# A change to a kernel

A Trainium2 kernel in raw Bass. Each change is traced through the code before it is run; then its result is given, and at the end why.

## The inputs

From the reference program:

~~~python
kernel_name = 'mk_adaln_attn_ffn_d1_seqx_r8_e214e0'
~~~

The reference program's inputs, by name, type and shape:

~~~text
x: float32 [8, 128, 512]
itok_B_0_7: int32 [8]
itok_B_0_23: int32 [8]
L0_cond_W: float32 [512, 512]
L0_cond_Wr: float32 [8, 512]
L0_cond_A: float32 [8, 16, 512]
L0_cond_B: float32 [8, 512, 16]
L0_attn_up_w: float32 [128, 512]
L0_attn_gate_w: float32 [128, 512]
L0_attn_local_point: float32 [128]
L0_attn_local_approx_output: float32 [512, 128]
L0_attn_fuse_weight: float32 [512, 128, 6]
L0_attn_discount_factor: float32 [6]
L0_attn_ffn_gate_w: float32 [1248, 512]
L0_attn_ffn_up_w: float32 [1248, 512]
L0_attn_ffn_down_w: float32 [512, 1248]
L0_cond2_W: float32 [512, 512]
L0_cond2_b: float32 [512]
L0_cond2_lora_As: float32 [32, 512, 16]
L0_cond2_lora_Bs: float32 [32, 16, 512]
L0_ffn_w1: float32 [1376, 512]
L0_ffn_w3: float32 [1376, 512]
L0_ffn_w2: float32 [512, 1376]
L0_ffn_lora_A1: float32 [16, 512]
L0_ffn_lora_B1: float32 [1376, 16]
L0_ffn_lora_A3: float32 [16, 512]
L0_ffn_lora_B3: float32 [1376, 16]
L0_ffn_lora_A2: float32 [16, 1376]
L0_ffn_lora_B2: float32 [512, 16]
~~~

## The kernel

This version passes the check below. Parts that the changes do not touch are left out, as marked.

~~~python
from contextlib import ExitStack
import concourse.bass as bass
from concourse import mybir
ALU = mybir.AluOpType
ACT = mybir.ActivationFunctionType
AX = mybir.AxisListType
F32 = mybir.dt.float32
F32R = mybir.dt.float32r
I32 = mybir.dt.int32
BF16 = mybir.dt.bfloat16
P = 128
BATCH, SEQ, D = 8, 128, 512
# ... lines 13 to 16 left out
KC = D // P
EXPERTS, RANK = 8, 16
# ... lines 19 to 28 left out
P_CB = P_CA + 1
P_UP = P_CB + 1
P_GATE = P_UP + 1
P_AP = P_GATE + 1
P_FFN = P_AP + 1 + ORDERS
PHASES = (((0, 5), (5, 5)), ((0, 6), (6, 5)))
CLASSIC = (0, 2)
RING = 4
WARM = 39
KS = 96
LO_A = slice(64, 96)
LO_B = slice(32, 64)
SU_LOADS = 6
S2_B = 3 * D
KB = TILES * RANK
TOP, BOTTOM = slice(0, KB), slice(KB, 2 * KB)
S_WR = 0
S_LP = S_WR + KC * EXPERTS
S_B2 = S_LP + 1
S_DISC = S_B2 + KC
S_REV = S_DISC + ORDERS
S_IOTA = S_REV + EXPERTS
S_MASK = S_IOTA + EXPERTS
S_ID = S_MASK + TILES
S_COLS = S_ID + P
FIRST = ([("x", 0, 0), ("w", 0, 0)] + [("x", 0, c) for c in range(1, KC)]
         + [("w", 0, 1), ("x", 1, 0), ("x", 1, 1), ("w", 0, 2), ("x", 1, 2), ("x", 1, 3), ("w", 0, 3)])
OUTPUTS = ([(0, c, slice(0, N), KC + c) for c in range(KC)] + [(1, c, slice(0, N), c) for c in range(KC - 1)]
           + [(1, KC - 1, slice(0, N // 2), KC - 1), (1, KC - 1, slice(N // 2, N), KC)])
SLOT = [p % RING for p in range(P_FFN)]
P_CHUNK, P_HALF, P_FULL = ([], []), [], []
for _s in range(2):
    for _ph, (_c0, _n) in enumerate(PHASES[_s]):
        for _i in range(_n):
            P_CHUNK[_s].append(len(SLOT))
# ... lines 64 to 70 stand in the diff
    if _s == 0:
        P_S13 = len(SLOT)
        P_S2 = P_S13 + 1
        P_W2 = P_S2 + 4
        SLOT += [3, 0, 1, 2, 3, 0, 1, 2, 3]
PIECES = len(SLOT)
PLANE = 7 * 256
PART1 = (slice(0, 256), slice(1536, 1792))
PART2 = (slice(256, 1792), slice(0, 1536))
RAW1 = (slice(0, 256), slice(2816, 3072))
RAW2 = (slice(512, 2048), slice(1024, 2560))
RAWS = {"A11": (0, 2816), "A21": (256, 2560), "A12": (512, 2304), "A22": (768, 2048)}
SUMS = {"S1": 1024, "S2": 1280, "S3": 1536, "S4": 1792}
OPERAND = {"A11": (0, 1536), "A12": (256, 1280), "A22": (512, 1024),
           "S1": (768, 0), "S2": (1024, 256), "S3": (1280, 512), "S4": (1536, 768)}
B11, B21, B22, T1, T2, T3, T4 = range(7)
B12 = T4
BANK_A, BANK_B, BANK_C, BANK_E = (2, 4), (3, 5), 1, 0
PASS = ((0, 2, 3, 1), (0, 4, 5, 1))
def x_count(h, c):
    return KC * h + c + 1
def place(s, c):
    for ph, (c0, n) in enumerate(PHASES[s]):
        if c0 <= c < c0 + n:
            return ph, c - c0, n
def build(nc, x, ids_b, slot_ids, small, pieces, lora_a, lora_b, stk_up, out):
    with ExitStack() as ctx:
        def sb(name, shape, dt=F32):
            return ctx.enter_context(nc.sbuf_tensor(name, shape, dt))
        def sem(name):
            return ctx.enter_context(nc.semaphore(name))
# ... lines 102 to 108 stand in the diff
        HF2 = [nc.alloc_sbuf_tensor_at(f"HF2{g}", [P, 2, N], F32, offset=G_AT + g * SLOT_BYTES) for g in (5, 7, 9, 11)]
        X = sb("X", [P, HALVES, KC, N])
        WU = sb("WU", [P, 2, 2, PLANE], F32R)
        DW = sb("DW", [P, 2, 2, N], F32R)
        raw = sb("raw", [P, 6, N])
        T = sb("T", [P, 8, N])
        ga_raw = sb("ga_raw", [P, BATCH * KC * RANK])
        sm = sb("sm", [P, S_COLS])
        idb = sb("idb", [P, BATCH], I32)
        idf = sb("idf", [P, BATCH])
        slot_i = sb("slot_i", [1, BATCH], I32)
        slot_f = sb("slot_f", [1, 3, BATCH])
        slot_ok = sb("slot_ok", [1, BATCH], I32)
        WR = sb("WR", [P, KC, 2, EXPERTS], F32R)
        warm = sb("warm", [P, P], BF16)
        unused = sb("unused", [P, 1])
        coef = sb("coef", [P, ORDERS])
        lang = sb("lang", [P, BATCH, EXPERTS])
        S13 = sb("S13", [KS, D], F32R)
        S2 = sb("S2", [KS, 4 * D], F32R)
        SU = sb("SU", [KS, 4 * P], F32R)
        su_raw = sb("su_raw", [KS, 4 * P])
        lg = sb("lg", [P, BATCH, EXPERTS])
        lg2 = sb("lg2", [P, BATCH, EXPERTS])
        eq = sb("eq", [P, 2, BATCH, EXPERTS])
        one1 = sb("one1", [P, BATCH, EXPERTS])
        one2 = sb("one2", [P, BATCH, EXPERTS])
        col = sb("col", [P, 8, BATCH])
        PS = ctx.enter_context(nc.psum_tensor("PS", [P, 8, N], F32))
        PB = [PS[:, i, :] for i in range(8)]
        raw_flat = raw[:].rearrange("p a n -> p (a n)")
        wu_flat = WU[:].rearrange("p a b n -> p (a b n)")
        def wu_at(k):
            return wu_flat[:, k:k + 2 * N].rearrange("p (b n) -> p b n", b=2)
        XS = [[HT[:, T2 + k // 2, k % 2] for k in range(KC)], [G[:, KC + k] for k in range(KC)]]
        CW = [G[:, k] for k in range(KC)]
        CA, CB, UPW, GATEW = G[:, 8], G[:, 9], DW[:, 0], DW[:, 1]
        GATED = [G[:, 10], G[:, 11]]
        APW = [wu_at(2 * N * m) for m in range(ORDERS + 1)]
        TERM = [[G[:, 2 * m + h] if m < ORDERS else DW[:, h] for m in range(ORDERS + 1)] for h in range(HALVES)]
        H = [[HT[:, (B11, B21)[c // 2], c % 2] for c in range(KC)], [HT[:, (B12, B22)[c // 2], c % 2] for c in range(KC)]]
        XS2 = [[HT[:, T1 + k // 2, k % 2] for k in range(KC)], [HT[:, T3, 0], HT[:, T3, 1], G[:, 10], G[:, 11]]]
        W2 = [G[:, 2 * k] for k in range(KC)]
        A2S = G[:, 8]
        B2S = DW
        MASKED = [wu_at(0), wu_at(2 * N)]
        gb_raw = T[:, 6:8, :]
        LT = T[0:2 * EXPERTS, 6:8, :]
        HFQ = [{B11: HF[:, 0, 0:2], B21: HF[:, 0, 2:4], B12: HF[:, 1, 0:2], B22: HF[:, 1, 2:4]},
               {B11: HF2[0][:], B21: HF2[1][:], B12: HF2[2][:], B22: HF2[3][:]}]
        LOGITS, LOWB, GATEST = (0, 2), (1, 6), (2, 0)
        LOGITST = LOGITS[0]
        BASE1 = ((3, 7, 4, 5), (0, 1, 2, 3))
        UPB, GATEB = (4, 6), (5, 7)
        APB = ((0, 1, 2, 3), (4, 5, 6, 7))
# ... lines 164 to 169 stand in the diff
        ids_in = sem("ids_in")
        slots_in = sem("slots_in")
        raw_in = [sem(f"raw_in{s}") for s in range(RING)]
        lora_a_in, lora_b_in = sem("lora_a_in"), sem("lora_b_in")
        su_in = sem("su_in")
        out_done = sem("out_done")
        warm_ready = sem("warm_ready")
        logits_t_done = sem("logits_t_done")
        logits_done = sem("logits_done")
        low_done = sem("low_done")
        gates_t_done = sem("gates_t_done")
        base_done = sem("base_done")
        upgate_done = sem("upgate_done")
        order_done = sem("order_done")
        approx_done = sem("approx_done")
        p1_done, p2_done, p3_done, p4_done = sem("p1_done"), sem("p2_done"), sem("p3_done"), sem("p4_done")
        p5_done, p6_done, p7_done = sem("p5_done"), sem("p6_done"), sem("p7_done")
        classic_done = sem("classic_done")
        half_read = sem("half_read")
        pass_done = sem("pass_done")
        down1_done, down2_done = sem("down1_done"), sem("down2_done")
        merge_done = sem("merge_done")
        hi_first = sem("hi_first")
        stacked_low = sem("stacked_low")
        hi_w = sem("hi_w")
        hi_x = sem("hi_x")
        hi_wr = sem("hi_wr")
        hi_low = sem("hi_low")
        hi_base = sem("hi_base")
        hi_term = sem("hi_term")
        hi_t = sem("hi_t")
        hi_g = sem("hi_g")
        silu = [sem("silu0"), sem("silu1")]
        copied_ab, copied_bc, copied_e = sem("copied_ab"), sem("copied_bc"), sem("copied_e")
        hi_x1 = sem("hi_x1")
# ... lines 205 to 219 left out
        base_ready = sem("base_ready")
# ... lines 221 to 238 left out
        merged = sem("merged")
# ... lines 240 to 243 left out
        def raw_slot(p):
            k = (0, 1, 4, 5)[SLOT[p]]
            return raw[:, k, :]
        def raw_count(p):
            return 16 * SLOT[:p + 1].count(SLOT[p])
        def before_in_slot(p):
            return max(q for q in range(p) if SLOT[q] == SLOT[p])
# ... lines 251 to 261 left out
        def unit(s, c):
            return C1 * s + c
        def merge_of(c):
            return c if c < 6 else 12 + (c - 6)
        MERGE_HALF, MERGE_FULL = 6, 17
        def par(s, c):
            return place(s, c)[1] % 2
        def wu_set(s, c):
            return (par(s, c) + s) % 2
        def wu_prior(s, c):
            ph, i, _ = place(s, c)
            return c - 2 if i >= 2 or place(s, c - 1)[1] % 2 == 1 else (c - 1 if i == 0 else c - 3)
        def g_pair(s, c, part):
            i = place(s, c)[1]
            return G[:, 2 * i:2 * i + 2, part, :]
        def g_of(s, c, h):
            return G[:, 2 * place(s, c)[1] + h]
        def full_w(s, j):
            return DW[:, j] if j < 2 else wu_at(2 * PLANE * (1 - s) + 2 * N * (j - 2))
        block = ctx.enter_context(nc.Block())
        @block.sync
        def _(sp):
            for kind, h, c in FIRST:
                if kind == "x":
                    sp.dma_start(X[:, h, c, :], x[h, c]).then_inc(x_in[h][c], 16)
                else:
                    sp.dma_start(raw_slot(P_CW + c), pieces[P_CW + c]).then_inc(raw_in[SLOT[P_CW + c]], 16)
            for p in range(RING, PIECES):
                sp.wait_ge(w_ready, before_in_slot(p) + 1)
                sp.dma_start(raw_slot(p), pieces[p]).then_inc(raw_in[SLOT[p]], 16)
            for n, (h, c, cols, _) in enumerate(OUTPUTS):
                sp.wait_ge(out_ready, n + 1)
                sp.dma_start(out[h, c, :, cols], X[:, h, c, cols]).then_inc(out_done, 16)
            sp.wait_ge(out_done, 16 * len(OUTPUTS))
        @block.gpsimd
        def _(pool):
# ... lines 298 to 308 stand in the diff
                for row in (b % TILES * RANK, KB + b % TILES * RANK):
                    pool.dma_start(gb_raw[row:row + RANK, b // TILES, :], lora_b[s]).then_inc(lora_b_in, 16)
            for q in range(1, SU_LOADS):
                pool.wait_ge(su_ready, q)
                pool.dma_start(su_raw[:], stk_up[q]).then_inc(su_in, 16)
        @block.scalar
        def _(act):
            def copy(o, i):
                return nc.scalar.activation(o, i, ACT.Copy)
            def x_hi(h, c):
                act.wait_ge(x_in[h][c], 16)
                copy(XS[h][c][:, 0, :], X[:, h, c, :]).then_inc(hi_x, 1)
            def w_hi(p, dst):
                act.wait_ge(raw_in[SLOT[p]], raw_count(p))
                copy(dst[:, 0, :], raw_slot(p)).then_inc(hi_w, 1)
            def gate_low(h):
                act.wait_ge(low_mul, h + 1)
                copy(GATED[h][:, 0, :], T[:, 2 + h, :]).then_inc(hi_low, 1)
            def base_hi(h, c):
                act.wait_ge(base_done, KC * h + c + 1)
                hi = copy(H[h][c][:, 0, :], PB[BASE1[h][c]][:])
                if h == 0:
                    hi = copy(HF[:, 0, c, :], PB[BASE1[h][c]][:])
                hi.then_inc(hi_base, 1)
            act.wait_ge(warm_ready, 1)
            nc.scalar.activation(unused[:], warm[:, 0:1], ACT.Exp)
            for kind, h, c in FIRST:
                if kind == "x":
                    x_hi(h, c)
                elif c:
                    w_hi(P_CW + c, CW[c])
                else:
                    act.wait_ge(raw_in[P_CW], raw_count(P_CW))
                    copy(CW[0][:, 0, 0:P], raw_slot(P_CW)[:, 0:P]).then_inc(hi_first, 1)
                    copy(CW[0][:, 0, P:], raw_slot(P_CW)[:, P:]).then_inc(hi_w, 1)
# ... lines 344 to 363 left out
            for m in range(ORDERS + 1):
                p = P_AP + m
                act.wait_ge(raw_in[SLOT[p]], raw_count(p))
# ... lines 367 to 390 left out
            def part1_hi(s, c, free, n):
                act.wait_ge(free, n)
                p = P_CHUNK[s][c]
                if s == 0:
                    act.wait_ge(raw_in[SLOT[p]], raw_count(p))
                else:
                    act.wait_ge(merged, merge_of(c) + 1)
# ... lines 398 to 404 left out
            def half_hi(s, q):
# ... lines 406 to 408 left out
                if s == 0:
                    act.wait_ge(raw_in[SLOT[p]], raw_count(p))
                else:
                    act.wait_ge(merged, MERGE_HALF + q + 1)
                copy(DW[:, q % 2, 0, :], raw_slot(p)).then_inc(hi_w, 1)
            def full_hi(s, j):
# ... lines 415 to 418 left out
                p = P_FULL[s] + j
                if s == 0:
                    act.wait_ge(raw_in[SLOT[p]], raw_count(p))
                else:
                    act.wait_ge(merged, MERGE_FULL + j + 1)
# ... lines 424 to 433 left out
            def copy_e(s, c):
# ... lines 435 to 437 left out
                copy(T[:, 4, :], PB[BANK_E]).then_inc(copied_e, 1)
            def silu_of(s, c, h, done, n, bank):
                act.wait_ge(done, n)
                if unit(s, c):
                    act.wait_ge(g_mul[h], unit(s, c))
                nc.scalar.activation(T[:, h, :], PB[bank], ACT.Silu).then_inc(silu[h], 1)
# ... lines 444 to 446 left out
            def g_hi(s, c):
                for h in range(HALVES):
                    act.wait_ge(g_mul[h], unit(s, c) + 1)
                copy(g_pair(s, c, 0), T[:, 2:4, :]).then_inc(hi_g, 1)
            def steady(s, c):
                part1_hi(s, c + 1, p4_done, fast(s, wu_prior(s, c + 1)) + 1)
                copy_bc(s, c, g_mul[0], unit(s, c))
# ... lines 454 to 457 left out
                copy_ab(s, c + 1, silu[1], unit(s, c - 1) + 1)
                fast_silu(s, c, 1)
            def su_hi(q):
                act.wait_ge(su_in, 16 * (q + 1))
                if q:
                    act.wait_ge(merge_done, merge_of(2 * q - 1) + 1)
                copy(SU[:], su_raw[:]).then_inc(hi_su, 1)
# ... lines 465 to 517 left out
            act.wait_ge(raw_in[SLOT[P_S13]], raw_count(P_S13))
            copy(S13[:], raw_slot(P_S13)[0:KS]).then_inc(hi_w, 1)
            for k in range(4):
                act.wait_ge(raw_in[SLOT[P_S2 + k]], raw_count(P_S2 + k))
                copy(S2[:, k * D:(k + 1) * D], raw_slot(P_S2 + k)[0:KS]).then_inc(hi_w, 1)
# ... lines 523 to 558 left out
            act.wait_ge(merged, 1)
# ... lines 560 to 567 left out
            act.wait_ge(merged, 2)
# ... lines 569 to 577 left out
            copy_ab(1, 2, g_mul[1], unit(1, 0) + 1)
# ... lines 579 to 584 left out
            copy_bc(1, 2, g_mul[1], unit(1, 1) + 1)
# ... lines 586 to 588 left out
            copy_ab(1, 3, g_mul[0], unit(1, 1) + 1)
# ... lines 590 to 595 left out
            copy_bc(1, 5, g_mul[0], unit(1, 5))
# ... lines 597 to 620 left out
            copy_bc(1, 10, g_mul[0], unit(1, 10))
# ... lines 622 to 631 left out
        def _(dve):
# ... lines 633 to 686 left out
            def base_lo(h, c):
                dve.wait_ge(hi_base, KC * h + c + 1)
                lo(H[h][c][:, 1, :], PB[BASE1[h][c]][:], H[h][c][:, 0, :]).then_inc(base_ready, 1)
# ... lines 690 to 774 left out
            def sums(s, c):
                p = P_CHUNK[s][c]
                if s == 0:
                    for k in range(2):
                        dve.wait_ge(raw_in[SLOT[p + k]], raw_count(p + k))
                else:
                    dve.wait_ge(merged, merge_of(c) + 1)
# ... lines 782 to 788 left out
                V.tensor_tensor(sum_at("S2"), sum_at("S1"), raws(s, c, "A11"), ALU.subtract).then_inc(dve_step, 1)
                dve.wait_ge(dve_step, n + 3)
                V.tensor_tensor(sum_at("S4"), raws(s, c, "A12"), sum_at("S2"), ALU.subtract).then_inc(sums_done, 1)
# ... lines 792 to 802 left out
            def full_lo(s, j):
                w_lo(P_FULL[s] + j, full_w(s, j))
            def add_b(s, c):
                bank = PB[BANK_B[par(s, c)]]
                dve.wait_ge(copied_bc, fast(s, c) + 1)
                dve.wait_ge(copied_e, fast(s, c) + 1)
                V.tensor_tensor(bank, bank, T[:, 4, :], ALU.add).then_inc(added_b, 1)
            def add_d(s, c):
                dve.wait_ge(p7_done, fast(s, c) + 1)
                V.tensor_tensor(T[:, 5, :], PB[BANK_C], T[:, 4, :], ALU.add).then_inc(added_d, 1)
            def mul0(s, c):
                dve.wait_ge(p4_done, fast(s, c) + 1)
                dve.wait_ge(silu[0], unit(s, c) + 1)
                V.tensor_tensor(T[:, 2, :], PB[BANK_C], T[:, 0, :], ALU.mult).then_inc(g_mul[0], 1)
            def mul1(s, c):
                dve.wait_ge(added_d, fast(s, c) + 1)
                dve.wait_ge(silu[1], unit(s, c) + 1)
                V.tensor_tensor(T[:, 3, :], T[:, 5, :], T[:, 1, :], ALU.mult).then_inc(g_mul[1], 1)
            def g_lo(s, c):
                dve.wait_ge(hi_g, unit(s, c) + 1)
                lo(g_pair(s, c, 1), T[:, 2:4, :], g_pair(s, c, 0)).then_inc(g_ready, 1)
            def steady(s, c):
                mul0(s, c - 1)
                if s and c % 2 == 0:
                    su_lo(c // 2 + 1)
                sums(s, c + 1)
                part1_lo(s, c + 1)
                g_lo(s, c - 1)
                add_b(s, c)
                add_d(s, c)
                part2_lo(s, c + 1)
            def pass_add(s, ph):
                for n, bank in enumerate(PASS[ph]):
                    o, h = 2 * ph + n // 2, n % 2
                    dve.wait_ge(pass_done, 8 * s + 4 * ph + n + 1)
                    V.tensor_tensor(X[:, h, o, :], PB[bank], X[:, h, o, :], ALU.add).then_inc(pass_added, 1)
            def su_lo(q):
                dve.wait_ge(hi_su, q + 1)
                V.tensor_tensor(SU[LO_B], su_raw[LO_B], f32(SU[LO_B]), ALU.subtract).then_inc(su_ready, 1)
            def merge_chunk(c):
                p = P_CHUNK[1][c]
                for k in range(2):
                    dve.wait_ge(raw_in[SLOT[p + k]], raw_count(p + k))
                dve.wait_ge(merge_done, merge_of(c) + 1)
                at = 0 if par(1, c) == 0 else 2048
                dst = raw_flat[:, at:at + 2 * N]
                update = PS[:, 6:8, :].rearrange("p b n -> p (b n)")
                V.scalar_tensor_tensor(dst, update, SCALING, dst, ALU.mult, ALU.add).then_inc(merged, 1)
            def merge_piece(p, n, bank):
                dve.wait_ge(raw_in[SLOT[p]], raw_count(p))
                dve.wait_ge(merge_done, n + 1)
                V.scalar_tensor_tensor(raw_slot(p), PB[bank], SCALING, raw_slot(p), ALU.mult, ALU.add).then_inc(merged, 1)
# ... lines 855 to 861 stand in the diff
            steps[0] += 2
            q1 = HFQ[0]
            dve.wait_ge(dve_step, steps[0])
            t_add(q1[B11], q1[B12], q1[B11])
            t_add(T[:, 6:8, :], q1[B22], q1[B12])
            dve.wait_ge(t_made, 1)
            t_add(q1[B22], q1[B22], q1[B11])
            dve.wait_ge(t_made, 3)
            t_add(q1[B21], q1[B21], q1[B22])
            t_lo(T1, q1[B11], 1)
            dve.wait_ge(t_made, 4)
            t_lo(T4, q1[B21], 2)
            t_lo(T2, q1[B22], 3)
            t_lo(T3, T[:, 6:8, :], 4)
            sums(0, 0)
            part1_lo(0, 0)
            part2_lo(0, 0)
            for h in range(HALVES):
                for c in range(KC):
                    dve.wait_ge(approx_done, KC * h + c + 1)
                    V.tensor_tensor(X[:, h, c, :], PB[APB[h][c]][:], X[:, h, c, :], ALU.add).then_inc(res_added, 1)
            sums(0, 1)
            part1_lo(0, 1)
            add_b(0, 0)
            add_d(0, 0)
            part2_lo(0, 1)
            mul1(0, 0)
            for c in range(1, 4):
                steady(0, c)
                mul1(0, c)
            mul0(0, 3)
            half_lo(0, 0)
            g_lo(0, 3)
            add_b(0, 4)
            add_d(0, 4)
# ... lines 897 to 899 left out
            g_lo(0, 4)
# ... lines 901 to 910 left out
            add_b(0, 5)
            add_d(0, 5)
# ... lines 913 to 919 left out
            g_lo(0, 8)
            add_b(0, 9)
            full_lo(0, 1)
            add_d(0, 9)
# ... lines 924 to 926 left out
            g_lo(0, 9)
# ... lines 928 to 931 left out
            for k in range(4):
                dve.wait_ge(hi_w, P_S2 + k + 1)
                rows, cols = LO_A if k < 3 else LO_B, slice(k * D, (k + 1) * D)
                V.tensor_tensor(S2[rows, cols], raw_slot(P_S2 + k)[rows], f32(S2[rows, cols]), ALU.subtract).then_inc(w_ready, 1)
# ... lines 936 to 961 left out
            def base2_lo(h, c):
                dve.wait_ge(hi_base, KC * (HALVES + h) + c + 1)
                lo(H[h][c][:, 1, :], q2[((B11, B21), (B12, B22))[h][c // 2]][:, c % 2, :], H[h][c][:, 0, :]).then_inc(base_ready, 1)
# ... lines 965 to 970 left out
            def classic_mul(c, h):
                dve.wait_ge(classic_done, 4 * c + 2 * h + 2)
                dve.wait_ge(silu[h], unit(1, c) + 1)
# ... lines 974 to 983 left out
            dve.wait_ge(base_ready, 4 * KC)
# ... lines 985 to 1000 left out
            g_lo(1, 0)
            sums(1, 2)
            part1_lo(1, 2)
            t_lo(T3, q2[B12], 7)
            classic_mul(1, 0)
            part2_lo(1, 2)
            merge_chunk(3)
            classic_mul(1, 1)
            dve.wait_ge(t_made, 8)
            t_lo(T4, q2[B21], 8)
            g_lo(1, 1)
            su_lo(2)
            sums(1, 3)
            part1_lo(1, 3)
            add_b(1, 2)
            add_d(1, 2)
            part2_lo(1, 3)
            merge_chunk(4)
            mul1(1, 2)
            for c in range(3, 5):
                steady(1, c)
                if c == 3:
                    merge_chunk(5)
                else:
                    merge_half(0)
                mul1(1, c)
            mul0(1, 4)
            half_lo(1, 0)
            g_lo(1, 4)
            add_b(1, 5)
            merge_half(1)
            add_d(1, 5)
            half_lo(1, 1)
            mul1(1, 5)
            mul0(1, 5)
            g_lo(1, 5)
            merge_half(2)
# ... lines 1038 to 1045 stand in the diff
            merge_chunk(6)
            sums(1, 6)
            part1_lo(1, 6)
            part2_lo(1, 6)
            merge_chunk(7)
            pass_add(1, 1)
            su_lo(4)
            sums(1, 7)
            part1_lo(1, 7)
            add_b(1, 6)
            add_d(1, 6)
            part2_lo(1, 7)
            merge_chunk(8)
            mul1(1, 6)
            for c in range(7, 10):
                steady(1, c)
                if c < 9:
# ... lines 1063 to 1079 stand in the diff
            g_lo(1, 10)
            merge_full(4)
            full_lo(1, 4)
            for n, (h, c, cols, bank) in enumerate(OUTPUTS):
                dve.wait_ge(down2_done, n + 1)
                V.tensor_tensor(X[:, h, c, cols], PB[bank][:, cols], X[:, h, c, cols], ALU.add).then_inc(out_ready, 1)
        @block.tensor
        def _(pe):
            def product(o, w, xx, cols, start, stop):
                pe.matmul(o, w[:, 1, cols], xx[:, 0, :], start=start, stop=False)
                pe.matmul(o, w[:, 0, cols], xx[:, 1, :], start=False, stop=False)
                return pe.matmul(o, w[:, 0, cols], xx[:, 0, :], start=False, stop=stop)
            def chunk(k):
                return slice(k * P, (k + 1) * P)
            def logits(h, k):
                bank, xk = PB[LOGITS[h]], XS[h][k]
                if k:
                    pe.matmul(bank[0:EXPERTS, :], WR[:, k, 0, :], xk[:, 1, :], start=False, stop=False,
                              skip_group_check=True)
                mm = pe.matmul(bank[0:2 * EXPERTS, :], WR[:, k, :, :].rearrange("p a e -> p (a e)"), xk[:, 0, :],
                               start=(k == 0), stop=(k == KC - 1))
                if k == 0:
                    pe.matmul(bank[0:EXPERTS, :], WR[:, k, 0, :], xk[:, 1, :], start=False, stop=False,
                              skip_group_check=True)
                if k == KC - 1:
                    mm.then_inc(logits_t_done, 1)
            def transpose_logits():
                for h in range(HALVES):
                    pe.wait_ge(logits_copied, HALVES)
                    for t in range(TILES):
                        a = (TILES * h + t) * 2 * EXPERTS
                        mm = pe.transpose(PB[LOGITST][:, a:a + 2 * EXPERTS], LT[:, h, chunk(t)],
                                          sm[0:2 * EXPERTS, S_ID:S_ID + 2 * EXPERTS])
                mm.then_inc(logits_done, 1)
            def low_rank(h, w, bank, ready, count, between=None):
                for k in range(KC):
# ... lines 1116 to 1118 left out
                    mm = product(PB[bank][:], w, XS[h][k], chunk(k), k == 0, k == KC - 1)
                mm.then_inc(low_done, 1)
            def base(xs, banks, ws, p0, frees, between=None):
                for k in range(KC):
# ... lines 1123 to 1125 left out
                    for o in range(KC):
                        if k == 0 and frees[o] is not None:
                            pe.wait_ge(*frees[o])
                        product(PB[banks[o]][:], ws[k], xs[k], chunk(o), k == 0, False)
            def add_low(h, banks, w, low, n):
                pe.wait_ge(low_ready, n)
                for o in range(KC):
                    product(PB[banks[o]][:], w, low, chunk(o), False, True).then_inc(base_done, 1)
            def transpose_gates(h):
                pe.wait_ge(gates_done, h + 1)
                for t in range(TILES):
                    mm = pe.transpose(PB[GATEST[h]][:, chunk(t)], T[:, 4 + h, chunk(t)], sm[:, S_ID:S_ID + P])
# ... lines 1138 to 1141 left out
            def base_0(k, between=None):
                pe.wait_ge(x_ready, x_count(0, k))
                pe.wait_ge(*((w_ready, P_CW + k + 1) if k else (first_ready, 1)))
                for o in range(KC):
# ... lines 1146 to 1149 left out
                    product(PB[BASE1[0][o]], CW[k], XS[0][k], chunk(o), k == 0, False)
# ... lines 1151 to 1170 left out
            base(XS[1], BASE1[1], CW, P_CW, [(gates_copied, 2), (low_mul, 1), (gates_copied, 1), (base_ready, 1)])
            frees = {0: (base_ready, 3), 1: (base_ready, 4), 2: (low_mul, 2), 3: (base_ready, 2)}
            for h in range(HALVES):
                for k in range(2):
                    pe.wait_ge(w_ready, (P_UP, P_GATE)[k] + 1)
                    pe.wait_ge(*frees[2 * h + k])
                    for c in range(KC):
                        pe.wait_ge(base_ready, KC * h + c + 1)
                        mm = product(PB[(UPB, GATEB)[k][h]][:], (UPW, GATEW)[k], H[h][c], chunk(c), c == 0, c == KC - 1)
# ... lines 1180 to 1182 left out
            for m, h in [(0, 0), (1, 0), (0, 1), (1, 1)] + [(m, h) for m in range(2, ORDERS + 1) for h in range(HALVES)]:
                pe.wait_ge(w_ready, P_AP + m + 1)
                pe.wait_ge(term_ready, split_count(h, m))
                for o in range(KC):
                    if m == 0 and h == 0:
                        pe.wait_ge(base_ready, KC + o + 1)
# ... lines 1189 to 1191 left out
                    mm = product(PB[APB[h][o]][:], APW[m], TERM[h][m], chunk(o), m == 0, m == ORDERS)
# ... lines 1193 to 1198 left out
            def fast_product(s, c, weight, moving, bank, start):
                w, at = WU[:, wu_set(s, c)], OPERAND[weight][par(s, c)]
                for kc in range(2):
                    cols, xx = slice(at + kc * P, at + (kc + 1) * P), HT[:, moving, kc]
                    pe.matmul(bank, w[:, 1, cols], xx[:, 0, :], start=start and kc == 0, stop=False, skip_group_check=not start)
                    pe.matmul(bank, w[:, 0, cols], xx[:, 1, :], start=False, stop=False, skip_group_check=not start)
                    mm = pe.matmul(bank, w[:, 0, cols], xx[:, 0, :], start=False, stop=kc == 1, skip_group_check=not start)
# ... lines 1206 to 1210 left out
            def p5(s, c, free, n, t=0):
# ... lines 1212 to 1215 left out
                fast_product(s, c, "S1", T1, PB[BANK_E], True).then_inc(p5_done, 1)
            def p6(s, c, t=0):
# ... lines 1218 to 1221 left out
                fast_product(s, c, "S2", T2, PB[BANK_B[par(s, c)]], False).then_inc(p6_done, 1)
# ... lines 1223 to 1238 left out
            def fast_chunk(s, c, after, e_free=None, next_free=None, t=(0, 0, 0, 0)):
                p6(s, c, t[1])
                p5(s, c, *(e_free or (copied_e, fast(s, c))), t=t[0])
                p2(s, c)
                p7(s, c, t[2])
                after()
                if next_free:
                    p1(s, c + 1, *next_free)
                p3(s, c)
                p4(s, c, t[3])
            def nothing():
                pass
            def half_step(s, n, ready=None):
# ... lines 1252 to 1254 left out
                pe.wait_ge(g_ready, unit(s, j) + 1)
                for k, bank in enumerate(PASS[ph]):
# ... lines 1257 to 1259 left out
                    mm = product(PB[bank], DW[:, n // 2 % 2], g_of(s, j, k % 2), slice(a, a + P), j == 0, j == count - 1)
                    if j == count - 1:
                        mm.then_inc(pass_done, 1)
                if n % 2:
                    if j == count - 1:
                        pe.wait_ge(pass_done, 8 * s + 4 * ph + 4)
                        pe.nop().then_inc(half_read, 1)
                    else:
                        mm.then_inc(half_read, 1)
            def down(s, h, j, done):
                c0, n = PHASES[s][1]
                pe.wait_ge(w_ready, P_FULL[s] + j + 1)
                pe.wait_ge(g_ready, unit(s, c0 + j) + 1)
                for o in range(KC):
                    mm = product(PB[DOWNB[h][o]], full_w(s, j), g_of(s, c0 + j, h), chunk(o), j == 0, j == n - 1)
                    if j == n - 1:
                        mm.then_inc(done, 1)
            def merge_mm(c):
                even = par(1, c) == 0
                pe.wait_ge(su_ready, c // 2 + 1)
                for d in range(KC):
                    bank = PB[6 + (d // 2 if even else 1 - d // 2)].rearrange("p (k a n) -> p a k n", k=2, a=2)[:, d % 2]
                    mm = pe.matmul(bank, S13[:, chunk(d)], SU[:, c % 2 * 2 * P:(c % 2 + 1) * 2 * P], start=True, stop=True)
                mm.then_inc(merge_done, 1)
            def merge_up(c):
                if c:
                    pe.wait_ge(merged, merge_of(c))
                merge_mm(c)
            def merge_half(q):
                pe.wait_ge(merged, MERGE_HALF + q)
                for k in range(2):
                    n = 2 * q + k
                    ph, j = n // 6, n % 6
                    mm = pe.matmul(PB[7][:, k * 256:(k + 1) * 256], S2[:, chunk(j)],
                                   S2[:, S2_B + ph * 256:S2_B + (ph + 1) * 256], start=True, stop=True)
# ... lines 1295 to 1304 stand in the diff
            p2(0, 0)
            p7(0, 0, 4)
            p1(0, 1, res_added, 5)
            p3(0, 0)
            p4(0, 0)
            for c in range(1, 4):
                fast_chunk(0, c, nothing, next_free=(silu[0], unit(0, c - 1) + 1))
            fast_chunk(0, 4, nothing)
            ready = [[(copied_e, 5), (silu[0], 5), (silu[1], 5), (g_mul[0], 5)],
                     [(pass_added, 1), (silu[0], 4), (silu[1], 4), (pass_added, 4)]]
            for n in range(9):
                half_step(0, n, ready[n // 5])
            p1(0, 5, pass_added, 2)
            half_step(0, 9)
            fast_chunk(0, 5, nothing, (pass_added, 5), (pass_added, 6))
            for c in range(6, 9):
                fast_chunk(0, c, nothing, next_free=(silu[0], unit(0, c - 1) + 1))
            fast_chunk(0, 9, nothing)
            for h in range(HALVES):
                for j in range(5):
                    down(0, h, j, down1_done)
            def low_rank2(h):
                bank = PB[LOW2B[h]]
                pe.wait_ge(lora_ready, h + 1)
                for k in range(KC):
                    pe.wait_ge(x1_ready, x_count(h, k))
                    both = A2S[:, h, chunk(k)]
                    if k:
                        pe.matmul(bank[TOP, :], both[:, TOP], XS2[h][k][:, 1, :], start=False, stop=False,
                                  skip_group_check=True)
                    mm = pe.matmul(bank[:], both, XS2[h][k][:, 0, :], start=(k == 0), stop=(k == KC - 1))
                    if k == 0:
                        pe.matmul(bank[TOP, :], both[:, TOP], XS2[h][k][:, 1, :], start=False, stop=False,
                                  skip_group_check=True)
                mm.then_inc(low_done, 1)
            def add_low2(h):
                pe.wait_ge(low_ready, HALVES + h + 1)
                pe.wait_ge(stacked_low, h + 1)
                for o in range(KC):
                    pe.matmul(PB[BASE2[h][o]][:], B2S[:, h, 1, chunk(o)], MASKED[h][:, 1, :], start=False, stop=False)
                    pe.matmul(PB[BASE2[h][o]][:], B2S[:, h, 0, chunk(o)], MASKED[h][:, 0, :], start=False,
                              stop=True).then_inc(base_done, 1)
            pe.wait_ge(x1_done, 1)
            low_rank2(0)
            base(XS2[0], BASE2[0], W2, P_W2, [(x1_done, 2), (x1_done, 3), (x1_done, 4), (x1_done, KC + 1)])
            pe.wait_ge(lora_ready, HALVES + 1)
            add_low2(0)
            pe.wait_ge(x1_done, KC + 2)
            low_rank2(1)
            def merge_first():
                pe.wait_ge(w_ready, P_S13 + 1)
                for k in range(2):
                    pe.wait_ge(base_ready, HALVES * KC + k + 2)
                merge_up(0)
            base(XS2[1], BASE2[1], W2, P_W2, [(x1_done, KC + 3), (x1_done, KC + 4), (low_mul, HALVES + 1), (base_ready, 2 * KC + 1)],
                 merge_first)
            add_low2(1)
            merge_up(1)
            def classic(c, h, k, free, n):
                piece_ready(1, c, 1)
                pe.wait_ge(free, n)
                w = WU[:, wu_set(1, c)]
                for d in range(KC):
                    if c == 0 and k == 0:
                        pe.wait_ge(base_ready, (HALVES + h) * KC + d + 1)
                    a = 2 * (d // 2) + k
                    a = (a if par(1, c) == 0 else 3 - a) * 256 + d % 2 * P
                    mm = product(PB[CLASSB[c][h][k]], w, H[h][d], slice(a, a + P), d == 0, d == KC - 1)
# ... lines 1373 to 1380 stand in the diff
            merge_up(3)
            classic(1, 1, 0, silu[0], unit(1, 0) + 1)
            p1(1, 2, silu[1], unit(1, 0) + 1)
            classic(1, 1, 1, g_mul[0], unit(1, 0) + 1)
            fast_chunk(1, 2, lambda: merge_up(4), (silu[1], unit(1, 1) + 1), (silu[0], unit(1, 1) + 1), (5, 6, 7, 8))
            fast_chunk(1, 3, lambda: merge_up(5), next_free=(silu[0], unit(1, 2) + 1))
            pe.wait_ge(w_ready, P_S2 + 4)
            fast_chunk(1, 4, lambda: merge_half(0), next_free=(silu[0], unit(1, 3) + 1))
            fast_chunk(1, 5, lambda: merge_half(1))
            merge_half(2)
            last = unit(1, 5) + 1
            ready = [[(copied_e, fast(1, 5) + 1), (silu[0], last - 1), (silu[1], last - 1), (g_mul[0], last)],
                     [(pass_added, 8 + 1), (silu[0], last), (silu[1], last), (pass_added, 8 + 4)]]
# ... lines 1394 to 1402 stand in the diff
                half_step(1, n, ready[n // 6])
# ... lines 1404 to 1415 stand in the diff
                if bank >= KC:
                    pe.wait_ge(out_ready, 1)
                for j in range(5):
                    mm = product(PB[bank][:, cols], full_w(1, j), g_of(1, 6 + j, h)[:, :, cols], chunk(o), j == 0, j == 4)
                mm.then_inc(down2_done, 1)
def kernel(**inputs):
    import numpy as np
    import concourse.bacc as bacc
    from concourse.bass_utils import run_bass_kernel_spmd
    a = {k: np.asarray(v) for k, v in inputs.items()}
    def by_chunk(w):
        return w.T.reshape(-1, P, w.shape[0]).transpose(1, 0, 2)
    def padded(w, rows):
        return np.concatenate([w, np.zeros((rows - w.shape[0],) + w.shape[1:], w.dtype)])
    def wide(w):
        return np.concatenate([w, np.zeros((w.shape[0], D - w.shape[1]), w.dtype)], axis=1)
    xs = a["x"].reshape(HALVES, N, KC, P).transpose(0, 2, 3, 1)
    pieces = list(by_chunk(a["L0_cond_W"]).transpose(1, 0, 2))
    pieces.append(by_chunk(a["L0_cond_A"].reshape(EXPERTS * RANK, D)).reshape(P, D))
    pieces.append(a["L0_cond_B"].transpose(0, 2, 1).reshape(EXPERTS * RANK, D))
    pieces.append(by_chunk(a["L0_attn_up_w"]).reshape(P, D))
    pieces.append(by_chunk(a["L0_attn_gate_w"]).reshape(P, D))
    pieces.append(a["L0_attn_local_approx_output"].T)
    pieces += list(a["L0_attn_fuse_weight"].transpose(2, 1, 0))
    def ffn(gate, up, down, phases, between):
        chunks = sum(n for _, n in phases)
        g, u = (by_chunk(padded(w, chunks * P)).reshape(P, KC, chunks, P) for w in (gate, up))
        down = padded(down.T, chunks * P).reshape(chunks, P, D)
        got = []
        for ph, (c0, n) in enumerate(phases):
            for i in range(n):
                for k in (slice(0, 2), slice(2, 4)):
                    pair = [w[:, k, c0 + i].reshape(P, D // 2) for w in (g, u)]
                    got.append(np.concatenate(pair if i % 2 == 0 else pair[::-1], axis=1))
            if ph == 0:
                halves = [down[c0 + j][:, s * D // 2:(s + 1) * D // 2] for s in range(2) for j in range(n)]
# ... lines 1452 to 1457 left out
    stacks = [np.concatenate([w] * 3) for w in
              [a13] + [padded(wide(a2[:, k:k + D]), 32) for k in range(0, C2 * P, D)] + [padded(a["L0_ffn_lora_B2"].T, 32)]]
# ... lines 1460 to 1465 left out
    stk_up = np.zeros((SU_LOADS, 2, 2 * RANK, 2, P), np.float32)
    for c in range(C2):
        for k, b in enumerate((b1, b3)):
            stk_up[c // 2, c % 2, k * RANK:(k + 1) * RANK, k if c % 2 == 0 else 1 - k] = b[:, c]
    stk_up = stk_up.transpose(0, 2, 1, 3, 4).reshape(SU_LOADS, 2 * RANK, 4 * P)
# ... lines 1471 to 1478 left out
        np.eye(P, dtype=np.float32),
    ], axis=1)
    arrays = {
# ... lines 1482 to 1488 left out
        "stk_up": np.concatenate([stk_up] * 3, axis=1),
# ... lines 1490 to 1499 left out
    return got.transpose(0, 3, 1, 2).reshape(BATCH, SEQ, D)
~~~

## The check

Each version is built for the chip and then run in the instruction-level simulator with its race detector on. The run must end, and the outputs must be finite and agree with the reference within bounds. A version can fail by a data race, a semaphore race, a deadlock, NaN or inf, wrong values, a read of memory that it has not written, or a refusal by the build. The simulator fills memory that was never written with NaN and refuses most reads of bytes that still belong to an earlier tile.

## Change 1, to the kernel above

~~~diff
--- before.py
+++ after.py
@@ -64,7 +64,7 @@
             SLOT += [0, 1] if _i % 2 == 0 else [3, 2]
         if _ph == 0:
             P_HALF.append(len(SLOT))
-            SLOT += [2, 3, 0, 1, 2] if _s == 0 else [0, 1, 2, 3, 2, 3]
+            SLOT += [2, 3, 2, 3, 2] if _s == 0 else [0, 1, 2, 3, 2, 3]
         else:
             P_FULL.append(len(SLOT))
             SLOT += [2, 3, 0, 1, 2]
@@ -102,7 +102,7 @@
         AT = 16512
         SLOT_BYTES = 2 * N * 4
         HT_AT, G_AT = AT, AT + 14 * SLOT_BYTES
-        sb("arena", [P, (26 * SLOT_BYTES + 64) // 4])
+        sb("arena", [P, 26 * SLOT_BYTES // 4])
         HT = nc.alloc_sbuf_tensor_at("HT", [P, 7, 2, 2, N], F32R, offset=HT_AT)
         G = nc.alloc_sbuf_tensor_at("G", [P, 12, 2, N], F32R, offset=G_AT)
         HF = nc.alloc_sbuf_tensor_at("HF", [P, HALVES, KC, N], F32, offset=HT_AT + T2 * 2 * SLOT_BYTES)
@@ -164,6 +164,7 @@
         CLASSB = (((0, 1), (2, 3)), ((4, 5), (0, 1)))
         DOWNB = ((4, 5, 6, 7), (0, 1, 2, 3))
         LOW2B = (4, 1)
+        MERGEB = (6, 7, 6, 7, 0)
         BASE2 = ((5, 6, 7, 0), (2, 3, 4, 5))
         x_in = [[sem(f"x_in{h}{c}") for c in range(KC)] for h in range(HALVES)]
         small_in = sem("small_in")
@@ -298,11 +299,11 @@
             pool.dma_start(sm[:], small).then_inc(small_in, 16)
             pool.dma_start(idb[:], ids_b).then_inc(ids_in, 16)
             pool.dma_start(slot_i[:], slot_ids).then_inc(slots_in, 16)
-            pool.dma_start(su_raw[:], stk_up[0]).then_inc(su_in, 16)
             pool.wait_ge(slots_ok, 1)
             for b in range(BATCH):
                 s = pool.value_load(slot_ok[0:1, b:b + 1], min_val=0, max_val=SLOTS - 1)
                 pool.dma_start(ga_raw[:, b * KC * RANK:(b + 1) * KC * RANK], lora_a[s]).then_inc(lora_a_in, 16)
+            pool.dma_start(su_raw[:], stk_up[0]).then_inc(su_in, 16)
             pool.wait_ge(t_ready, 4)
             for b in range(BATCH):
                 s = pool.value_load(slot_ok[0:1, b:b + 1], min_val=0, max_val=SLOTS - 1)
@@ -855,7 +856,7 @@
             def merge_half(q):
                 merge_piece(P_HALF[1] + q, MERGE_HALF + q, 7)
             def merge_full(j):
-                merge_piece(P_FULL[1] + j, MERGE_FULL + j, (6, 7, 6, 7, 0)[j])
+                merge_piece(P_FULL[1] + j, MERGE_FULL + j, MERGEB[j])
             for k in range(2):
                 V.tensor_tensor(HF[:, 1, 2 * k:2 * k + 2, :], f32(HT[:, (B12, B22)[k], :, 0, :]),
                                 f32(HT[:, (B12, B22)[k], :, 1, :]), ALU.add).then_inc(dve_step, 1)
@@ -1038,8 +1039,8 @@
             half_lo(1, 2)
             merge_half(3)
             half_lo(1, 3)
+            merge_half(4)
             pass_add(1, 0)
-            merge_half(4)
             half_lo(1, 4)
             merge_half(5)
             half_lo(1, 5)
@@ -1063,17 +1064,17 @@
                     merge_chunk(c + 2)
                 else:
                     merge_full(0)
+                    merge_full(1)
                 mul1(1, c)
             mul0(1, 9)
             full_lo(1, 0)
-            merge_full(1)
+            g_lo(1, 9)
+            add_b(1, 10)
+            merge_full(2)
             full_lo(1, 1)
-            g_lo(1, 9)
-            merge_full(2)
-            add_b(1, 10)
+            add_d(1, 10)
+            merge_full(3)
             full_lo(1, 2)
-            merge_full(3)
-            add_d(1, 10)
             full_lo(1, 3)
             mul1(1, 10)
             mul0(1, 10)
@@ -1295,10 +1296,9 @@
                 mm.then_inc(merge_done, 1)
             def merge_full(j):
                 pe.wait_ge(merged, MERGE_FULL + max(j - 1, 0))
-                bank = (6, 7, 6, 7, 0)[j]
-                if bank == BANK_E:
+                if MERGEB[j] == BANK_E:
                     pe.wait_ge(copied_e, fast(1, 10) + 1)
-                pe.matmul(PB[bank], S2[:, chunk(6 + j)], S2[:, S2_B:S2_B + D], start=True, stop=True).then_inc(merge_done, 1)
+                pe.matmul(PB[MERGEB[j]], S2[:, chunk(6 + j)], S2[:, S2_B:S2_B + D], start=True, stop=True).then_inc(merge_done, 1)
             p1(0, 0, res_added, 3)
             p5(0, 0, res_added, 1, t=1)
             p6(0, 0, 3)
@@ -1373,8 +1373,8 @@
                 mm.then_inc(classic_done, 1)
             classic(0, 0, 0, base_ready, HALVES * KC + 4)
             classic(0, 0, 1, low_mul, HALVES + 2)
+            classic(0, 1, 0, base_ready, 3 * KC + 1)
             merge_up(2)
-            classic(0, 1, 0, base_ready, 3 * KC + 1)
             classic(0, 1, 1, base_ready, 3 * KC + 2)
             classic(1, 0, 0, base_ready, 3 * KC + 3)
             classic(1, 0, 1, base_ready, 3 * KC + 4)
@@ -1394,9 +1394,9 @@
             for n in range(12):
                 if n in (2, 4, 6):
                     merge_half(2 + n // 2)
-                if n == 8:
+                if n == 7:
                     merge_up(6)
-                if n == 10:
+                if n == 9:
                     merge_up(7)
                 if n == 11:
                     p1(1, 6, pass_added, 8 + 2)
@@ -1404,12 +1404,12 @@
             fast_chunk(1, 6, lambda: merge_up(8), (pass_added, 8 + 5), (pass_added, 8 + 6))
             for c in range(7, 9):
                 fast_chunk(1, c, lambda: merge_up(c + 2), next_free=(silu[0], unit(1, c - 1) + 1))
-            fast_chunk(1, 9, lambda: merge_full(0), next_free=(silu[0], unit(1, 8) + 1))
-            def merge_rest():
-                for j in range(1, 5):
-                    merge_full(j)
-            fast_chunk(1, 10, merge_rest)
-            pe.wait_ge(merged, MERGE_FULL + 4)
+            def merge_two(j):
+                merge_full(j)
+                merge_full(j + 1)
+            fast_chunk(1, 9, lambda: merge_two(0), next_free=(silu[0], unit(1, 8) + 1))
+            fast_chunk(1, 10, lambda: merge_two(2))
+            merge_full(4)
             for j in range(5):
                 down(1, 0, j, down2_done)
             for h, o, cols, bank in OUTPUTS[KC:]:
~~~

### Trace

1. The hunks, in order.
 - SLOT for `P_HALF[0]`: [2,3,0,1,2] becomes [2,3,2,3,2]; it touches the raw slots and `raw_in`.
 - Arena: loses 64 bytes.
 - `MERGEB = (6, 7, 6, 7, 0)` names the bank tuple.
 - Pool: the first `su_raw` load moves behind the `ga_raw` loads.
 - DVE `merge_full` uses MERGEB.
 - DVE: `merge_half(4)` moves ahead of `pass_add(1, 0)`.
 - DVE tail: merge_full(1), (2) and (3) move among `g_lo`, `add_b`, `add_d`, `full_lo`.
 - PE `merge_full` uses MERGEB.
 - PE: `merge_up(2)` moves behind `classic(0, 1, 0, ...)`.
 - PE: `merge_up(6)` moves to n=7 and `merge_up(7)` to n=9.
 - PE tail: `merge_two(0)` in chunk 9, `merge_two(2)` in chunk 10, then `merge_full(4)`; `pe.wait_ge(merged, MERGE_FULL + 4)` is removed.

2. Slots. Can the s=0 halves starve? Chunks 0 to 4 use [0,1],[3,2],[0,1],[3,2],[0,1]. Half 0 follows chunk 3 in slot 2, half 1 follows it in slot 3, half 2 waits for half 0, half 3 for half 1, half 4 for half 2. Chunk 5 then reuses slots 0 and 1 after chunk 4. Each load waits `before_in_slot(p) + 1`, and `raw_slot`, `raw_count` and `before_in_slot` all derive from SLOT. Every wait points at an earlier piece, so there is no cycle among the loads. Chunk 5 still finds its operands at columns 0 to 1023, as RAWS expects. The DVE order around chunk 5 is in left-out lines.

3. Arena. With N=512, SLOT_BYTES is 4096 and 26 slots make 106496 bytes. HT and G occupy 16512 to 123008. If the arena starts at 16512 it still covers them. If it starts at 16448 it ends at 122944 and X overlaps G's last 64 bytes. The allocator's base is not printed, so this stays an open risk and not a finding.

4. Pool. Does anyone count `su_in` against the old order? `su_hi(0)` waits `su_in` 16, and load q=1 waits `su_ready`. The first load precedes `pool.wait_ge(t_ready, 4)`, so it is only issued later. The semaphore belongs to this stream alone.

5. DVE `merge_half(4)`. It waits `merge_done` 11. PE issues its matmul before half_step 4, after `merged` >= 10, which DVE's merge_half(3) gives. Its raw slot 2 is free after half_lo(1,2), which comes earlier on DVE. `pass_add(1, 0)` needs half_step 5, whose weights are half 2, already ready. It closes.

6. PE n=7. `merge_up(6)` waits merged >= 12, thus merge_half(5) on DVE. Ahead of that stand pass_add(1,0), fed by step 5, and half_lo(1,4), whose DW buffer is released by step 5; the matmul of merge_half(5) is issued at n=6. `su_ready` 4 comes from su_lo(3) in steady(1,4). At n=9 merged >= 13 needs merge_chunk(6), behind half_lo(1,5), whose buffer is freed by step 7. No cycle appears in the printed lines; the ScalarE order is left out.

7. Classic. `classic(0,1,0)` waits base_ready 13, and DVE waits `base_ready` 4*KC=16 on its own path before lines 985 to 1000. `merge_up(2)` still waits merged >= 2. Nothing printed makes base_ready depend on merge 2.

8. Tail, chunk 9. PE merge_full(0) waits merged >= 17 (merge_chunk(10) done) and writes bank 6; merge_full(1) has the same threshold, 17 + max(0,0), and writes bank 7. Both banks have been read by then. DVE merge_full(0) waits merge_done 18 and merge_full(1) waits 19, both issued inside fast_chunk(1,9). Their raw slots 2 and 3 follow chunk 9. It closes.

9. Tail, chunk 10. After p7, PE merge_full(2) waits merged >= 18 and writes bank 6. merge_full(3) waits merged >= 19 and writes bank 7, whose earlier content DVE merge_full(1) has consumed. Then come p3, p4 and merge_full(4), which waits merged >= 17+3=20 and copied_e, and writes bank 0. So 20 proves that DVE merges 0, 1 and 2 are finished. The read of bank 7 by DVE merge_full(3) is increment 21.

10. What protects bank 7 afterwards? The old line `pe.wait_ge(merged, MERGE_FULL + 4)` waited exactly 21. Now `down(1, 0, 0, down2_done)` follows. Its waits are `w_ready, P_FULL[1] + 1`, met by full_lo(1,0), and g_ready for unit(1,6). Both are met on DVE before merge_full(3). Then `DOWNB[0]` = (4,5,6,7): o=2 writes bank 6, covered by merged 20. o=3 writes bank 7 with start=True, while DVE `V.scalar_tensor_tensor(raw_slot(p), PB[7], ...)` for j=3 may still be pending.

11. Could another wait supply 21 indirectly? The new DVE order is add_b(10), merge_full(2), full_lo(1), add_d(10), merge_full(3), full_lo(2). p4 refills BANK_C, which add_d reads, so its hidden wait plausibly names `added_d`; that increment now comes before merge_full(3). In the old order add_d followed it. `copied_e` comes from ScalarE copy_e, which does not need merge 3. down with j=1 waits for full_lo(1), also earlier, and j=2 waits w_ready for full_lo(2), but that is after the j=0 write. The bodies of p3 and p4 are not printed; nothing else shown gives the edge.

12. Does timing help? PE has p3, p4, merge 4 and nine matmuls before bank 7, so the values may well come out right. That is no order: the engines are unsynchronised processors, and the Trainium skill's PSUM page says a TensorE write meeting a VectorE read in the same bank and quadrant is a collision, to be guarded by a semaphore per bank. A race detector reports the missing edge.

13. Weighing. The bank 7 write in down(1,0,0) against DVE's merge_full(3) read is unordered in every schedule. The arena trim is a lesser, undecided risk. No deadlock was found. The forecast is a data race on PSUM bank 7.

Verdict before the run: it fails with a data race (chance of passing: 7 in 100).

### Result

The version failed with a data race.

~~~text
PsumBankConflict: PSUM bank conflict (core 0): PE WRITE(PS) and the earlier DVE READ(PS) both use PSUM bank 7, partitions 0-31, and nothing orders them: the earlier instruction is DVE instruction #439 and engine PE is only synchronized with DVE instructions through #438.
Prior Instruction I-2249 : DVE TensorScalarPtr wait:S[merge_done]>=21 out=[dt.float32@raw_set+512:[[3072, 128], [1, 512]]] in=[dt.float32@PS_set+3584:[[4096, 128], [1, 512]], 2, dt.float32@raw_set+512:[[3072, 128], [1, 512]]] op0=AluOpType.mult reverse0=False op1=AluOpType.add reverse1=False apply_transpose=False is_tensor_scalar_addr=False is_scalar_tensor_tensor=True is_tensor_tensor_scan=False negate_second_output=False  update:S[merged]++1
Current Instruction I-4675 :  PE Matmult out=[dt.float32@PS_set+3584:[[4096, 128], [1, 512]]] in=[dt.float32r@G_50_set:[[12288, 128], [1, 512]], dt.float32r@DW_set+896:[[2048, 128], [1, 128]]] start_tensor_calc=True stop_tensor_calc=False tile_size=(128, 128) tile_position=(0, 0) 
~~~

## Trying a fix

Step 10 found this fault. DVE instruction #439 (I-2249), waiting `merge_done` >= 21, is `merge_full(3)`; its read of bank 7 makes `merged` 21. PE's I-4675 is the j=0, o=3 write. `merge_full(4)` waits only for 20, matching #438. Restoring the removed wait for 21 supplies the edge.

~~~diff
--- before.py
+++ after.py
@@ -1411,4 +1411,5 @@
             fast_chunk(1, 10, lambda: merge_two(2))
             merge_full(4)
+            pe.wait_ge(merged, MERGE_FULL + 4)
             for j in range(5):
                 down(1, 0, j, down2_done)
~~~

The wait for 21 stands before every `down(1, 0, ...)` write, so the read of bank 7 is finished first. It cannot close a cycle in the printed code: `merge_full(3)` needs `merge_done` 21 and `add_d(1, 10)`, whose PE work is issued earlier. Bank 0 is covered by the wait for `full_lo(1, 4)` before the second half. The shortened arena and the left-out ScalarE order could still hide a second fault, but the reordered merges count out correctly. Chance of passing: 88 in 100.

The patched version passed the check.

The run confirms that the wait for 21 closes the race; the patched version was not run on a chip. The patch cures the fault and keeps every hunk but the wait's removal. The writes to banks 4 to 6 now also wait for that read. One phrase is false: "matching #438". Count 20 comes from `merge_full(2)`, with `full_lo(1, 1)` and `add_d(1, 10)` between it and #439; #438 is likely `add_d`, reached through a left-out wait.

## Why change 1 failed

The deciding rule is the PSUM page of the Trainium skill: accesses of two engines to one bank and quadrant need a semaphore between them. Before the change, the removed wait for `MERGE_FULL + 4` gave that order ahead of every `down(1, ...)`. On a chip, an overlap would raise `PSUM_COLLISION` and can corrupt the read. PE's work in between does not order the two accesses (not run on a chip).

The trace in hindsight. The forecast of the race was right, and by the real cause. Steps 9 and 10 decided it: 20 against 21, then o=3 into bank 7. Step 11's guess that p4's hidden wait names `added_d` rested on left-out lines; the message's "through #438" fits it. The nine matmuls of step 12 recount as 3 × 3. The arena doubt of step 3 led to no failure in the check: the patched version keeps the trimmed arena and passed. It likewise keeps the SLOT change, the later `su_raw` load and the moved `merge_up` calls, so the conclusions of steps 2, 4, 6 and 7 hold in the simulator for the version as a whole, though no run tested one of these hunks alone.

To carry over. When a merge schedule is regrouped and a wait is dropped, compare the highest count still waited on with the increment of the last reader of each PSUM bank that the next matmul group overwrites. Check too whether another instruction moved ahead of that reader, so that its semaphore no longer covers it.
